# Expert-weight split in the attention phase: work spread over ScalarE, GpSimd, VectorE and DMA, with new semaphores and start-up order

A Trainium2 kernel in raw Bass, reviewed for correctness before it was run.

## The reference

~~~python
import numpy as np
import jax
import jax.numpy as jnp
def _softmax(x, axis=-1):
    return jax.nn.softmax(x, axis=axis)
def _gelu(x):
    return jax.nn.gelu(x, approximate=True)
def _silu(x):
    return jax.nn.silu(x)
def _sigmoid(x):
    return jax.nn.sigmoid(x)
def _layernorm(x, axis=-1, eps=1e-05):
    m = jnp.mean(x, axis=axis, keepdims=True)
    v = jnp.var(x, axis=axis, keepdims=True)
    return (x - m) / jnp.sqrt(v + eps)
def _scatter_add(tgt, idx, src, axis=0):
    return tgt.at[idx].add(src)
def _segment_sum(src, seg, n):
    return jax.ops.segment_sum(src, seg, n)
kernel_name = 'mk_metaformer_d1_conv_nchw768_r4_6ead0f'
def setup_inputs(seed: int=0):
    np.random.seed(seed)
    _w = jnp.asarray
    def _rec_inputs():
        import jax
        import jax.numpy as jnp
        _gk = jax.random.key(seed)
        x = -0.0002221 + 1 * jax.random.normal(jax.random.fold_in(_gk, 1), (8, 192, 16, 16), jnp.float32)
        return x
    x = _rec_inputs()
    def _L0_conv_setup():
        import jax, jax.numpy as jnp
        import numpy as np
        WS = 8
        NH = 12
        DM = 192
        HD = DM // NH
        SCALE = float(HD) ** 0.5
        def _make_rel_coords():
            coords = np.stack(np.meshgrid(np.arange(WS), np.arange(WS), indexing='ij'))
            coords = coords.reshape(2, -1)
            rel = coords[:, :, None] - coords[:, None, :]
            rel = rel.transpose(1, 2, 0) + (WS - 1)
            rel[:, :, 0] *= 2 * WS - 1
            return jnp.asarray(rel.sum(-1), dtype=jnp.int32)
        key = jax.random.key(seed)
        ks = jax.random.split(key, 7)
        B, H, W = (8, 16, 16)
        return {'x': jax.random.normal(ks[0], (B, DM, H, W), dtype=jnp.float32), 'Wq': jax.random.normal(ks[1], (DM, DM), dtype=jnp.float32) * 0.02, 'Wk': jax.random.normal(ks[2], (DM, DM), dtype=jnp.float32) * 0.02, 'Wv': jax.random.normal(ks[3], (DM, DM), dtype=jnp.float32) * 0.02, 'Wo_w': jax.random.normal(ks[4], (DM, DM), dtype=jnp.float32) * 0.02, 'Wo_b': jax.random.normal(ks[5], (DM,), dtype=jnp.float32) * 0.02, 'rel_pos_bias': jax.random.normal(ks[6], (NH, (2 * WS - 1) ** 2), dtype=jnp.float32) * 0.02, 'rel_coords': _make_rel_coords()}
    _L0_conv_all = _L0_conv_setup()
    _L0_conv_in = {k: v for k, v in _L0_conv_all.items() if k in ('Wq', 'Wk', 'Wv', 'Wo_w', 'Wo_b', 'rel_pos_bias', 'rel_coords')}
    del _L0_conv_all
    def _L0_ffn_setup():
        import jax, jax.numpy as jnp
        import numpy as np
        D_MODEL = 192
        D_FF = 768
        N_EXPERTS = 9
        key = jax.random.key(seed)
        ks = jax.random.split(key, 7)
        scale = 0.02
        return {'x': jax.random.normal(ks[0], (2, 256, D_MODEL), jnp.float32), 'Ws': jax.random.normal(ks[1], (D_MODEL, N_EXPERTS), jnp.float32) * scale, 'bs': jnp.zeros((N_EXPERTS,), jnp.float32), 'W1': jax.random.normal(ks[2], (N_EXPERTS, D_MODEL, D_FF), jnp.float32) * scale, 'b1': jnp.zeros((N_EXPERTS, D_FF), jnp.float32), 'W2': jax.random.normal(ks[3], (N_EXPERTS, D_FF, D_MODEL), jnp.float32) * scale, 'b2': jnp.zeros((N_EXPERTS, D_MODEL), jnp.float32)}
    _L0_ffn_all = _L0_ffn_setup()
    _L0_ffn_in = {k: v for k, v in _L0_ffn_all.items() if k in ('Ws', 'bs', 'W1', 'b1', 'W2', 'b2')}
    del _L0_ffn_all
    return {'x': x, 'L0_conv_Wq': _L0_conv_in['Wq'], 'L0_conv_Wk': _L0_conv_in['Wk'], 'L0_conv_Wv': _L0_conv_in['Wv'], 'L0_conv_Wo_w': _L0_conv_in['Wo_w'], 'L0_conv_Wo_b': _L0_conv_in['Wo_b'], 'L0_conv_rel_pos_bias': _L0_conv_in['rel_pos_bias'], 'L0_conv_rel_coords': _L0_conv_in['rel_coords'], 'L0_ffn_Ws': _L0_ffn_in['Ws'], 'L0_ffn_bs': _L0_ffn_in['bs'], 'L0_ffn_W1': _L0_ffn_in['W1'], 'L0_ffn_b1': _L0_ffn_in['b1'], 'L0_ffn_W2': _L0_ffn_in['W2'], 'L0_ffn_b2': _L0_ffn_in['b2']}
def reference(x, L0_conv_Wq, L0_conv_Wk, L0_conv_Wv, L0_conv_Wo_w, L0_conv_Wo_b, L0_conv_rel_pos_bias, L0_conv_rel_coords, L0_ffn_Ws, L0_ffn_bs, L0_ffn_W1, L0_ffn_b1, L0_ffn_W2, L0_ffn_b2):
    import jax
    import jax.numpy as jnp
    def _L0_conv_ref(x, Wq, Wk, Wv, Wo_w, Wo_b, rel_pos_bias, rel_coords):
        import jax, jax.numpy as jnp
        import numpy as np
        WS = 8
        NH = 12
        DM = 192
        HD = DM // NH
        SCALE = float(HD) ** 0.5
        def _make_rel_coords():
            coords = np.stack(np.meshgrid(np.arange(WS), np.arange(WS), indexing='ij'))
            coords = coords.reshape(2, -1)
            rel = coords[:, :, None] - coords[:, None, :]
            rel = rel.transpose(1, 2, 0) + (WS - 1)
            rel[:, :, 0] *= 2 * WS - 1
            return jnp.asarray(rel.sum(-1), dtype=jnp.int32)
        B, C, H, W = x.shape
        nh, nw = (H // WS, W // WS)
        L = WS * WS
        xw = x.reshape(B, C, nh, WS, nw, WS).transpose(0, 2, 4, 3, 5, 1).reshape(B, nh, nw, L, C)
        def proj(Wm):
            y = jnp.einsum('bhwlc,oc->bhwlo', xw, Wm)
            return y.reshape(B, nh, nw, L, NH, HD).transpose(0, 1, 2, 4, 3, 5)
        q, k, v = (proj(Wq), proj(Wk), proj(Wv))
        bias = rel_pos_bias[:, rel_coords]
        attn = jnp.einsum('bhwnld,bhwnmd->bhwnlm', q, k) / SCALE + bias
        p = jax.nn.softmax(attn, axis=-1)
        o = jnp.einsum('bhwnlm,bhwnmd->bhwnld', p, v)
        o = o.reshape(B, nh, nw, NH, WS, WS, HD)
        o = o.transpose(0, 3, 6, 1, 4, 2, 5).reshape(B, C, H, W)
        return jnp.einsum('bchw,oc->bohw', o, Wo_w) + Wo_b[None, :, None, None]
    def _L0_ffn_ref(x, Ws, bs, W1, b1, W2, b2):
        import jax, jax.numpy as jnp
        import numpy as np
        D_MODEL = 192
        D_FF = 768
        N_EXPERTS = 9
        B, S, d = x.shape
        xt = x.reshape(-1, d)
        route_prob = jax.nn.softmax(xt @ Ws + bs, axis=-1)
        p = jnp.max(route_prob, axis=-1)
        routes = jnp.argmax(route_prob, axis=-1)
        h = jax.nn.gelu(jnp.einsum('td,edf->tef', xt, W1) + b1, approximate=False)
        out = jnp.einsum('tef,efd->ted', h, W2) + b2
        common = out[:, 0, :]
        sel = jnp.take_along_axis(out, routes[:, None, None], axis=1)[:, 0, :]
        scaling = (p / jax.lax.stop_gradient(p))[:, None]
        pe = p[:, None]
        final = jnp.where((routes == 0)[:, None], common * scaling, pe * sel + (1.0 - pe) * common)
        return final.reshape(B, S, d)
    def _gn(v, G=32, eps=1e-05):
        B_, C_, H_, W_ = v.shape
        g = v.reshape(B_, G, C_ // G, H_, W_)
        m = jnp.mean(g, axis=(2, 3, 4), keepdims=True)
        s = jnp.var(g, axis=(2, 3, 4), keepdims=True)
        return ((g - m) / jnp.sqrt(s + eps)).reshape(v.shape)
    def _ln_c(v, eps=1e-06):
        m = jnp.mean(v, axis=1, keepdims=True)
        s = jnp.var(v, axis=1, keepdims=True)
        return (v - m) / jnp.sqrt(s + eps)
    def _ln_t(v, eps=1e-05):
        m = jnp.mean(v, axis=-1, keepdims=True)
        s = jnp.var(v, axis=-1, keepdims=True)
        return (v - m) / jnp.sqrt(s + eps)
    def _to_tokens(v):
        B_, C_, H_, W_ = v.shape
        return v.reshape(B_, C_, H_ * W_).transpose(0, 2, 1)
    def _from_tokens(t, like):
        B_, C_, H_, W_ = like.shape
        return t.transpose(0, 2, 1).reshape(B_, C_, H_, W_)
    x = x + _L0_conv_ref(_ln_c(x), L0_conv_Wq, L0_conv_Wk, L0_conv_Wv, L0_conv_Wo_w, L0_conv_Wo_b, L0_conv_rel_pos_bias, L0_conv_rel_coords)
    t = _to_tokens(x)
    t = t + _L0_ffn_ref(_ln_t(t), L0_ffn_Ws, L0_ffn_bs, L0_ffn_W1, L0_ffn_b1, L0_ffn_W2, L0_ffn_b2)
    x = _from_tokens(t, x)
    return x
_drawn_inputs = setup_inputs
def setup_inputs(seed=0):
    import zlib
    import numpy as np
    out = dict(_drawn_inputs(seed))
    spreads = {'L0_ffn_bs': (0.0, 2.0), 'L0_ffn_b1': (0.0, 0.316), 'L0_ffn_b2': (0.0, 0.1)}
    factors = {'L0_conv_Wq': 8.0,
     'L0_conv_Wk': 8.0,
     'L0_conv_Wv': 5.713,
     'L0_conv_Wo_w': 5.68,
     'L0_conv_rel_pos_bias': 8.0,
     'L0_ffn_Ws': 2.694,
     'L0_conv_Wo_b': 5.44}
    for name, (base, spread) in spreads.items():
        noise = np.random.default_rng([zlib.crc32(name.encode()), seed]).standard_normal(out[name].shape)
        drawn = base * np.exp(spread * noise) if base else spread * noise
        out[name] = jnp.asarray(drawn.astype(out[name].dtype))
    for name, factor in factors.items():
        out[name] = (out[name] * factor).astype(out[name].dtype)
    return out
~~~

## The kernel before

This version passed the check below.

Parts that the change does not touch are left out, as marked.

~~~python
from contextlib import ExitStack
import concourse.bass as bass
from concourse import mybir
F32 = mybir.dt.float32
F16 = mybir.dt.float16
I32 = mybir.dt.int32
U32 = mybir.dt.uint32
ALU = mybir.AluOpType
ACT = mybir.ActivationFunctionType
AX = mybir.AxisListType.X
B, C, IMG = 8, 192, 16
WS, NH = 8, 12
HD = C // NH
L = WS * WS
T = 128
NT = B * IMG * IMG // T
TPI = IMG * IMG // T
CH = 96
NE, FF = 9, 768
NF = FF // 128
NR = (NT * T + NE * (T - 1)) // T
TBL = (2 * WS - 1) ** 2
TH = (TBL + 1) // 2
HA = 128 // HD
HC = NH - HA
RC = HC * HD
NP = NH // 2
VW = HD + 1
PASSES = ((0, 0), (0, 1), (1, 0))
SV = 16.0
SF = 64.0
S_SCALE = 1.0 / float(HD) ** 0.5
LC = C - 128
TAIL = 128 - LC
XW = 2 * C + TAIL
KB = LC + 2
ER = 32
HI, MIX, BIAS, LO = range(4)
X_HI, X_LO, X_MIX, X_BIAS = range(4)
PACKED = ((HI, X_HI, 128), (LO, X_HI, 128), (HI, X_LO, 128), (MIX, X_MIX, 128), (BIAS, X_BIAS, KB))
# ... lines 41 to 50 left out
def build(nc, x, Wq, Wk, Wv, Wo_w, Wo_b, rpb, rel, Ws, bs, W1, b1, W2, b2, out):
    xs = nc.dram_tensor("sorted_tokens", (NR * T, 2 * C), F16, kind="Internal").ap()
    ys = nc.dram_tensor("sorted_outputs", (NR * T, C), F32, kind="Internal").ap()
    b1_rows = nc.dram_tensor("b1_rows", (2, NE, FF), F16, kind="Internal").ap()
    bias_by_head = nc.dram_tensor("bias_by_head", (NH, L, L), F32, kind="Internal").ap()
    with ExitStack() as whole:
        def sbw(name, shape, dt):
            return whole.enter_context(nc.sbuf_tensor(name, shape, dt))
        def sem(name):
            return whole.enter_context(nc.semaphore(name))
# ... lines 61 to 84 left out
def attention(nc, g):
# ... lines 86 to 93 left out
    VB = 4
    XI = 2
    HOT_E, WATT_E = NE - 6, NE - 2
    SB = 3
    HP = 32
    LG = L // 4
    with ExitStack() as ctx:
        def sb(name, shape, dt):
            return ctx.enter_context(nc.sbuf_tensor(name, shape, dt))
        def pb(name, cols, dt=F32):
            return ctx.enter_context(nc.psum_tensor(name, [128, cols], dt))
        def sem(name):
            return ctx.enter_context(nc.semaphore(name))
# ... lines 107 to 130 left out
        rden = sb("rden", [128, NH], F32)
        zeros = xhT[:, NT - 2:, :, :].rearrange("p t b n -> p (t b n)")[:, 0:FF]
        HL = L // 2
        idx = [xhl[:, :, :].rearrange("p t c -> p (t c)")[:, 0:2 * HL * L].bitcast(I32),
# ... lines 135 to 138 left out
        b2stage = room[0:2 * ER, 512:512 + C]
        b1stage = room[0:NE, 1024:1024 + FF]
        B1_TILE = 8
        b1hl = xhT[0:NE, B1_TILE:, :, :].rearrange("p t b n -> p (t b n)")[:, 0:2 * FF].rearrange(
            "p (a f) -> p a f", a=2)
        w2flat = w2s[:, :, :, :, :].rearrange("p e a f c -> p (e a f c)")
        per_e = 2 * NF * C
        hot = w2flat[0:TH, HOT_E * per_e:HOT_E * per_e + 2 * L * L].rearrange("p (k l m) -> p k l m", k=2, l=L)
        away = sc[:, :, :].rearrange("p s c -> p (s c)").bitcast(F16)[:, 0:2 * HL * L].rearrange(
# ... lines 148 to 167 left out
        consts0 = sem("consts0")
        consts = sem("consts")
        dve_consts = sem("dve_consts")
        tails_ready = sem("tails_ready")
        wt_mm = sem("wt_mm")
        wt_kept = sem("wt_kept")
        small_hi = sem("small_hi")
        small_lo = sem("small_lo")
        hot_ready = sem("hot_ready")
        bias_mm = sem("bias_mm")
        bias_kept = sem("bias_kept")
        bias_stored = sem("bias_stored")
        away_ready = sem("away_ready")
        bias_ready = sem("bias_ready")
        w1_scaled = sem("w1_scaled")
        w2_scaled = sem("w2_scaled")
        w1_hi = sem("w1_hi")
        w1_low0 = sem("w1_low0")
        w1_zeroed = sem("w1_zeroed")
        b1_parked = sem("b1_parked")
        b1_stored = sem("b1_stored")
        w1_lo = sem("w1_lo")
        w2_hi = sem("w2_hi")
        w2_lo = sem("w2_lo")
        xT_mm = sem("xT_mm")
        x_kept = sem("x_kept")
        stat1 = sem("stat1")
        mv1 = sem("mv1")
        rstd1a = sem("rstd1a")
        rstd1 = sem("rstd1")
        xn_ready = sem("xn_ready")
        xnT_mm = sem("xnT_mm")
        xnT_ready = sem("xnT_ready")
# ... lines 201 to 225 left out
        xh_ready = sem("xh_ready")
        xh_hi = sem("xh_hi")
        xh_lo = sem("xh_lo")
        xhT_mm = sem("xhT_mm")
        xhT_ready = sem("xhT_ready")
        lg_mm = sem("lg_mm")
        lg_kept = sem("lg_kept")
        PE_PROGRAM = (("x_to_tokens", 0), ("project_values", 1), ("weights_to_keys_1", 4),
                      ("output_projection", 5), ("xh_to_channels", 7), ("project", 1), ("scores_0", 2),
                      ("attend", 4), ("logits", 7), ("normed_to_channels", 0), ("scores_1", 1),
                      ("weights_to_keys_0", 3), ("attended_to_channels", 4))
        ACT_PROGRAM = (("keep_x", 0), ("keep_attendedT", 5), ("v_high", 1), ("weightsT_hi_1", 4), ("split", 0),
                       ("keep_queries", 1), ("keep_xhT", 7), ("exponentials", 3), ("xh_high", 6), ("split", 0),
                       ("keep_normedT", 0), ("weightsT_hi_0", 3))
        DVE_PROGRAM = (("statistics_1", 0), ("weightsT_lo_0", 4), ("v_low", 1), ("weightsT_lo_1", 4),
                       ("residual", 5), ("xh", 6), ("normed", 0), ("head_blocks", 1), ("add_bias_0", 2),
                       ("normalise", 4), ("keep_logits", 7), ("add_bias_1", 1), ("row_max", 2))
        POOL_PROGRAM = (("rstd_1", 0), ("softmax_shift", 3), ("split", 0), ("rstd_2", 5), ("xh_low", 6),
                        ("split", 0))
        STEPS = NT + 1 + max(lag for program in (PE_PROGRAM, ACT_PROGRAM, DVE_PROGRAM, POOL_PROGRAM)
                             for _, lag in program)
        FIRST_SCORES = 1
        QUARTERS = 4 * (NE - 1)
        FIRST_SPLIT = 2
        STEPS = max(STEPS, FIRST_SPLIT + QUARTERS // 2)
        BIAS_BANKS = (p_s[:, 0:512], p_s[:, 512:1024])
        SCORE_COLS = (slice(0, HA * L), slice(HA * L, NH * L))
        WINDOW_HEADS = [(w, h) for w in range(2) for h in range(2)]
        def values(w, h):
            return p_v[w * L:(w + 1) * L, 0:C].rearrange("p (n h d) -> p n h d", n=NP, h=2)[:, :, h, :]
        def stages(step, program, functions, split):
            by_name = {f.__name__: f for f in functions}
            quarter = 2 * (step - FIRST_SPLIT)
            for name, lag in program:
                if name == "split":
                    if 0 <= quarter < QUARTERS:
                        split(quarter // 4, (0, 2, 1, 3)[quarter % 4])
                        quarter += 1
                elif 0 <= step - lag < NT:
# ... lines 265 to 272 left out
        def _(sp):
            def packed(stage, weights, loaded):
                sp.dma_start(stage[:, HI, :], weights[0:128]).then_inc(loaded, 16)
                for half in range(2):
                    sp.dma_start(stage[half * LC:(half + 1) * LC, MIX, :], weights[128:C]).then_inc(loaded, 16)
            def image(b):
                if b >= XI:
# ... lines 280 to 299 left out
            packed(wsr, Ws, small_loaded)
            sp.dma_start(wsr[0:LC, BIAS, :], Ws[128:C]).then_inc(small_loaded, 16)
            for place in (LC, LC + 1):
                sp.dma_start(wsr[place:place + 1, BIAS, :], bs.unsqueeze(0)).then_inc(small_loaded, 16)
            sp.dma_start(b1stage, b1).then_inc(small_loaded, 16)
            for half in range(2):
                sp.dma_start(b2stage[half * ER:half * ER + NE, :], b2).then_inc(small_loaded, 16)
            image(1)
            sp.wait_ge(consts0, 7)
            sp.dma_start(w1s[LC:128, :, BIAS, :], zeros[LC:128, :].unsqueeze(1).to_broadcast([128 - LC, NE, FF])
                         ).then_inc(w1_zeroed, 16)
            for e in range(NE):
                if e >= 1:
                    sp.wait_ge(w1_hi, 2 * e)
                    sp.wait_ge(w1_lo, 2 * e)
                packed(w1stage, W1[e], w1_loaded)
                if e >= 1:
                    sp.wait_ge(w2_hi, 2 * e)
                    sp.wait_ge(w2_lo, 2 * e)
                sp.dma_start(w2stage[:, :, :], W2[e].rearrange("(f p) c -> p f c", p=128)).then_inc(w2_loaded, 16)
                if e + 2 < B:
                    image(e + 2)
                if e == 0:
                    bias_to_queries()
                if e == 0:
                    sp.wait_ge(small_lo, 6)
                    sp.wait_ge(w1_zeroed, 16)
                    sp.dma_start(b1_rows.rearrange("a e f -> e a f"), b1hl).then_inc(b1_parked, 16)
                    sp.wait_ge(b1_parked, 16)
                    for half in range(2):
                        sp.dma_start(w1s[LC + half:LC + half + 1, :, BIAS, :], b1_rows[half:half + 1, :, :]
                                     ).then_inc(b1_stored, 16)
            sp.wait_ge(xs_zeroed, 16)
            sp.wait_ge(b1_stored, 16 * 2)
            sp.wait_ge(w1_loaded, 16 * 3 * NE)
            sp.wait_ge(w2_loaded, 16 * NE)
        @block.gpsimd
        def _(pool):
            pool.memset(ident[:, :], 0.0).then_inc(consts0, 1)
            pool.memset(ident16[:, :], 0.0).then_inc(consts0, 1)
            pool.memset(tri[:, :], 1.0).then_inc(consts0, 1)
            pool.memset(mask[:, :], 1.0).then_inc(consts0, 1)
            pool.memset(ltm[:, :, :], 1.0).then_inc(consts0, 1)
            pool.memset(zeros, 0.0).then_inc(consts0, 1)
            pool.memset(minus_half[:, :], -0.5).then_inc(consts0, 1)
            pool.wait_ge(consts0, 7)
            for m in (ident, ident16):
                pool.affine_select(out=m[:, :], in_=m[:, :], compare_op=ALU.not_equal, fill=1.0, base=0,
                                   pattern=[[-1, 128]], channel_multiplier=1).then_inc(consts0, 1)
            pool.affine_select(out=tri[:, :], in_=tri[:, :], compare_op=ALU.is_gt, fill=0.0, base=0,
                               pattern=[[1, 128]], channel_multiplier=-1).then_inc(consts0, 1)
# ... lines 351 to 369 left out
            def softmax_shift(t):
                pool.wait_ge(s_max, t + 1)
                s = sc[:, t % SB, :].rearrange("p (h m) -> p h m", h=NH)
                pool.tensor_tensor(s, s, mx[:, t % 2, :].unsqueeze(2).to_broadcast([128, NH, L]),
                                   ALU.subtract).then_inc(s_sub, 1)
            def inverse_deviation(t, ln, eps, ready, shifted, done):
                r = rstd[:, ln, t % 2:t % 2 + 1]
                pool.wait_ge(ready, t + 1)
                pool.tensor_scalar(r, mv[:, ln, t % 2, 1:2], eps, None, ALU.add).then_inc(shifted, 1)
                pool.wait_ge(shifted, t + 1)
                pool.tensor_tensor(r, r, minus_half[:, :], ALU.pow).then_inc(done, 1)
            def rstd_1(t):
                if t >= 2:
                    pool.wait_ge(xn_ready, t - 1)
                inverse_deviation(t, 0, 1e-6, mv1, rstd1a, rstd1)
            def rstd_2(t):
                if t >= 2:
                    pool.wait_ge(xh_ready, t - 1)
                inverse_deviation(t, 1, 1e-5, mv2, rstd2a, rstd2)
            def xh_low(t):
                pool.wait_ge(xh_hi, t + 1)
                pool.tensor_tensor(xhl[:, t, C:2 * C], xhf[:, :], xhl[:, t, 0:C], ALU.subtract
                                   ).then_inc(xh_lo, 1)
            def split_low(e, k):
                if k < 2:
                    pool.wait_ge(w1_hi, 2 * e + k + 1)
                    c = slice(k * FF // 2, (k + 1) * FF // 2)
                    pool.tensor_tensor(w1s[:, e, LO, c], w1stage[:, HI, c], w1s[:, e, HI, c], ALU.subtract
                                       ).then_inc(w1_low0, 1)
                    pool.wait_ge(w1_low0, 2 * e + k + 1)
                    mix = w1s[LC:128, e, MIX, c]
                    pool.tensor_tensor(mix, w1stage[LC:128, MIX, c], mix, ALU.subtract).then_inc(w1_lo, 1)
                    pool.wait_ge(w1_lo, 2 * e + k + 1)
                else:
                    r = slice((k - 2) * NF // 2, (k - 1) * NF // 2)
                    pool.wait_ge(w2_hi, 2 * e + k - 1)
                    pool.tensor_tensor(w2s[:, e, 1, r, :], w2stage[:, r, :], w2s[:, e, 0, r, :], ALU.subtract
                                       ).then_inc(w2_lo, 1)
            for step in range(STEPS):
                if step == 4:
                    pool.dma_start(xs.rearrange("(j p) c -> p j c", p=T),
                                   zeros[:, 0:2 * C].unsqueeze(1).to_broadcast([128, NR, 2 * C])).then_inc(xs_zeroed, 16)
                stages(step, POOL_PROGRAM, (rstd_1, softmax_shift, rstd_2, xh_low), split_low)
        @block.scalar
        def _(act):
            for i in range(2):
                act.dma_start(idx[i], rel.rearrange("l m -> (l m)")[i * HL * L:(i + 1) * HL * L].unsqueeze(0)
                              .to_broadcast([128, HL * L])).then_inc(idx_loaded[i], 16)
            def keep_weights():
                for m, bank in enumerate((p_qk, p_v, p_t[0], p_t[1])):
                    act.wait_ge(wt_mm, m + 1)
                    act.activation(wT[:, :, m * C:(m + 1) * C] if m < 3 else woT[0:CH, :, :],
                                   bank[0:CH, 0:2 * C].rearrange("p (k o) -> p k o", k=2), ACT.Copy,
                                   scale=SV if m == 2 else 1.0).then_inc(wt_kept, 1)
            def keep_table():
                act.wait_ge(tab_mm, 1)
                act.activation(tab16[:, :, 0, 0:NH], p_s[0:TH, 0:2 * NH].rearrange("p (k h) -> p k h", k=2), ACT.Copy
                               ).then_inc(small_hi, 1)
            def small_weights():
                act.wait_ge(small_loaded, 16 * 10)
                act.activation(ws16[:, HI:BIAS + 1, :], wsr[:, :, :], ACT.Copy, scale=SF).then_inc(small_hi, 1)
                act.activation(b2s[:, :], b2stage[:, :], ACT.Copy, scale=SF).then_inc(small_hi, 1)
                act.activation(b1hl[:, 0, :], b1stage, ACT.Copy, scale=SF).then_inc(small_hi, 1)
            def away_from_row():
                act.wait_ge(consts, 1)
                for i in range(2):
# ... lines 436 to 438 left out
            def keep_bias():
                act.wait_ge(bias_mm, 1)
                for b, bank in enumerate(BIAS_BANKS):
                    act.activation(bias_rows[:, b, :], bank, ACT.Copy).then_inc(bias_kept, 1)
            def keep_x(t):
                act.wait_ge(xT_mm, t + 1)
                act.activation(x2[:, t, :], p_x[:, 0:C], ACT.Copy).then_inc(x_kept, 1)
            def keep_normedT(t):
                act.wait_ge(xnT_mm, t + 1)
# ... lines 448 to 450 left out
                act.activation(xnT[:, t % 2, :, :], p_n[0:CH, 0:2 * T].rearrange("p (k n) -> p k n", k=2),
                               ACT.Copy).then_inc(xnT_ready, 1)
            def keep_queries(t):
                act.wait_ge(qk_mm, t + 1)
                if t >= 2:
                    act.wait_ge(s_mm[0], t - 1)
                    act.wait_ge(s_mm[1], t - 1)
                act.activation(q[:, t % 2, :, :], p_qk[:, 0:2 * T].rearrange("p (c n) -> p c n", c=2), ACT.Copy
                               ).then_inc(q_kept, 1)
                if t == 0:
                    keep_bias()
            def v_high(t):
# ... lines 463 to 465 left out
                for w, h in WINDOW_HEADS:
                    act.activation(v2[h * L:(h + 1) * L, t % VB, 0, w, :, h, 0:HD], values(w, h), ACT.Copy
                                   ).then_inc(v_hi, 1)
            def exponentials(t):
                act.wait_ge(s_sub, t + 1)
                act.activation(sc[:, t % SB, :], sc[:, t % SB, :], ACT.Exp).then_inc(p_ready, 1)
            def weightsT_hi(t, h):
# ... lines 473 to 475 left out
                act.activation(pT[:, t % 2, 0, 3 * h:3 * h + 3, :],
                               p_t[h][:, 0:3 * T].rearrange("p (n q) -> p n q", n=3), ACT.Copy).then_inc(pT_hi[h], 1)
            def weightsT_hi_0(t):
                weightsT_hi(t, 0)
            def weightsT_hi_1(t):
                weightsT_hi(t, 1)
            def keep_attendedT(t):
# ... lines 483 to 485 left out
                act.activation(oT[0:CH, :, :], p_n[0:CH, 0:2 * T].rearrange("p (k n) -> p k n", k=2),
                               ACT.Copy).then_inc(oT_ready, 1)
            def xh_high(t):
                act.wait_ge(xh_ready, t + 1)
                act.activation(xhl[:, t, 0:C], xhf[:, :], ACT.Copy).then_inc(xh_hi, 1)
            def keep_xhT(t):
                act.wait_ge(xhT_mm, t + 1)
                if t == B1_TILE:
                    act.wait_ge(b1_stored, 16 * 2)
                if t == NT - 2:
                    act.wait_ge(xs_zeroed, 16)
                    act.wait_ge(w1_zeroed, 16)
                act.activation(xhT[:, t, :, :], p_n[:, 0:2 * T].bitcast(F16).rearrange("p (b n) -> p b n", b=4),
                               ACT.Copy).then_inc(xhT_ready, 1)
            def split_high(e, k):
                if k < 2:
                    if k == 0:
                        act.wait_ge(w1_loaded, 16 * 3 * (e + 1))
                    c = slice(k * FF // 2, (k + 1) * FF // 2)
                    act.activation(w1stage[:, :, c], w1stage[:, :, c], ACT.Copy, scale=SF).then_inc(w1_scaled, 1)
                    act.wait_ge(w1_scaled, 2 * e + k + 1)
                    act.activation(w1s[0:LC, e, BIAS, c], w1stage[0:LC, MIX, c], ACT.Copy)
                    act.activation(w1s[:, e, HI:MIX + 1, c], w1stage[:, :, c], ACT.Copy).then_inc(w1_hi, 1)
                else:
                    if k == 2:
                        act.wait_ge(w2_loaded, 16 * (e + 1))
                        if e >= HOT_E:
                            act.wait_ge(bias_mm, 1)
                            act.wait_ge(wt_mm, 4)
                    r = slice((k - 2) * NF // 2, (k - 1) * NF // 2)
                    act.activation(w2stage[:, r, :], w2stage[:, r, :], ACT.Copy, scale=SF).then_inc(w2_scaled, 1)
                    act.wait_ge(w2_scaled, 2 * e + k - 1)
                    act.activation(w2s[:, e, 0, r, :], w2stage[:, r, :], ACT.Copy).then_inc(w2_hi, 1)
            away_from_row()
            for step in range(STEPS):
                if step == 1:
                    keep_weights()
                    keep_table()
                if step == 3:
                    small_weights()
                stages(step, ACT_PROGRAM, (keep_x, keep_normedT, keep_queries, v_high, exponentials, weightsT_hi_0,
                                           weightsT_hi_1, keep_attendedT, xh_high, keep_xhT), split_high)
        @block.vector
        def _(dve):
            dve.memset(tab[:, :], 0.0).then_inc(dve_consts, 1)
            dve.memset(wsr[LC:128, BIAS, :], 0.0).then_inc(dve_consts, 1)
            dve.memset(b2stage[:, :], 0.0).then_inc(dve_consts, 1)
            dve.memset(v2[:, :, 0, :, :, :, :], 0.0).then_inc(dve_consts, 1)
            dve.memset(tab16[:, :, :, :], 0.0).then_inc(dve_consts, 1)
# ... lines 535 to 546 left out
            def table_low():
                dve.wait_ge(small_hi, 1)
                dve.tensor_tensor(tab16[:, :, 1, 0:NH], p_s[0:TH, 0:2 * NH].rearrange("p (k h) -> p k h", k=2),
                                  tab16[:, :, 0, 0:NH], ALU.subtract).then_inc(small_lo, 1)
            def small_weights():
                dve.wait_ge(small_hi, 4)
                dve.wait_ge(consts, 1)
                for lo, src, hi in (
                        (ws16[:, LO, :], wsr[:, HI, :], ws16[:, HI, :]),
                        (ws16[LC:128, MIX, :], wsr[LC:128, MIX, :], ws16[LC:128, MIX, :]),
                        (ws16[LC:LC + 1, BIAS, :], wsr[LC:LC + 1, BIAS, :], ws16[LC:LC + 1, BIAS, :]),
                        (b2s[ER:2 * ER, :], b2stage[ER:2 * ER, :], b2s[ER:2 * ER, :]),
                        (b1hl[:, 1, :], b1stage, b1hl[:, 0, :])):
                    dve.scalar_tensor_tensor(out=lo, in0=src, scalar=SF, in1=hi, op0=ALU.mult,
                                             op1=ALU.subtract).then_inc(small_lo, 1)
                dve.tensor_scalar(pid[ER:2 * ER, :], pid[ER:2 * ER, :], float(-ER), None, ALU.add)
            def one_hots():
                for i in range(2):
                    dve.wait_ge(away_ready, i + 1)
                    for k in range(2):
                        dve.tensor_scalar(hot[:, k, i * HL:(i + 1) * HL, :].rearrange("p l m -> p (l m)"),
                                          away[0:TH, i, :], float(k * TH), None, ALU.is_equal).then_inc(hot_ready, 1)
            def normed(t):
                dve.wait_ge(rstd1, t + 1)
                if t >= 1:
                    dve.wait_ge(xnT_mm, t)
                dve.tensor_scalar(xn[:, :], x2[:, t, :], mv[:, 0, t % 2, 0:1], rstd[:, 0, t % 2:t % 2 + 1],
                                  ALU.subtract, ALU.mult).then_inc(xn_ready, 1)
            def statistics_1(t):
                dve.wait_ge(x_kept, t + 1)
                dve.bn_stats(stat[:, 0, t % 2, :], x2[:, t, :]).then_inc(stat1, 1)
                dve.wait_ge(stat1, t + 1)
                dve.bn_aggr(mv[:, 0, t % 2, :], stat[:, 0, t % 2, :]).then_inc(mv1, 1)
            def head_blocks(t):
                dve.wait_ge(qk_mm, t + 1)
                dve.wait_ge(q_kept, t + 1)
# ... lines 583 to 585 left out
                for dst, rows, heads, chunk in ((ka, 128, HA, 2), (kc, RC, HC, 3)):
                    keys = p_qk[0:rows, chunk * T:(chunk + 1) * T].rearrange("p (w m) -> p w m", w=2)
                    shape = [rows, 2, heads, L]
                    blk = dve.tensor_tensor(
                        dst[:, t % 2, :, :, :], keys.unsqueeze(2).to_broadcast(shape),
                        mask[0:rows, 0:heads].unsqueeze(1).unsqueeze(3).to_broadcast(shape), ALU.mult)
                blk.then_inc(kbd_ready, 1)
            def v_low(t):
                dve.wait_ge(v_hi, 4 * t + 4)
                for w, h in WINDOW_HEADS:
                    hi, lo = (v2[h * L:(h + 1) * L, t % VB, a, w, :, h, 0:HD] for a in range(2))
                    dve.tensor_tensor(lo, values(w, h), hi, ALU.subtract).then_inc(v_lo, 1)
            def add_bias(t, h):
                cols = SCORE_COLS[h]
# ... lines 600 to 605 left out
                dve.scalar_tensor_tensor(out=sc[:, t % SB, cols], in0=p_s[:, cols], scalar=S_SCALE,
                                         in1=bias[:, cols], op0=ALU.mult, op1=ALU.add).then_inc(s_biased[h], 1)
            def add_bias_0(t):
                add_bias(t, 0)
            def add_bias_1(t):
                add_bias(t, 1)
            def row_max(t):
                dve.wait_ge(s_biased[0], t + 1)
                dve.wait_ge(s_biased[1], t + 1)
# ... lines 615 to 618 left out
            def weightsT_lo(t, h):
# ... lines 620 to 622 left out
                dve.tensor_tensor(pT[:, t % 2, 1, 3 * h:3 * h + 3, :],
                                  p_t[h][:, 0:3 * T].rearrange("p (n q) -> p n q", n=3),
                                  pT[:, t % 2, 0, 3 * h:3 * h + 3, :], ALU.subtract).then_inc(pT_lo[h], 1)
            def weightsT_lo_0(t):
                weightsT_lo(t, 0)
            def weightsT_lo_1(t):
                weightsT_lo(t, 1)
            def normalise(t):
                dve.wait_ge(pv_mm, t + 1)
                heads = p_v[:, 0:NH * VW].rearrange("p (h d) -> p h d", h=NH)
# ... lines 633 to 638 left out
                dve.tensor_tensor(on[:, :].rearrange("p (h d) -> p h d", h=NH), heads[:, :, 0:HD],
                                  rden[:, :].unsqueeze(2).to_broadcast([128, NH, HD]), ALU.mult).then_inc(o_norm, 1)
            def residual(t):
                dve.wait_ge(wo_mm, t + 1)
                dve.scalar_tensor_tensor(out=x2[:, t, :], in0=p_x[:, 0:C], scalar=1.0, in1=x2[:, t, :],
                                         op0=ALU.mult, op1=ALU.add).then_inc(x2_ready, 1)
                dve.wait_ge(x2_ready, t + 1)
                dve.bn_stats(stat[:, 1, t % 2, :], x2[:, t, :]).then_inc(stat2, 1)
                dve.wait_ge(stat2, t + 1)
                dve.bn_aggr(mv[:, 1, t % 2, :], stat[:, 1, t % 2, :]).then_inc(mv2, 1)
            def xh(t):
                dve.wait_ge(rstd2, t + 1)
                if t >= 1:
                    dve.wait_ge(xh_hi, t)
                    dve.wait_ge(xh_lo, t)
                dve.tensor_scalar(xhf[:, :], x2[:, t, :], mv[:, 1, t % 2, 0:1], rstd[:, 1, t % 2:t % 2 + 1],
                                  ALU.subtract, ALU.mult).then_inc(xh_ready, 1)
            def keep_logits(t):
                dve.wait_ge(lg_mm, t + 1)
                dve.tensor_scalar(lg[:, t, :], p_x[:, 0:NE], 1.0 / SF, None, ALU.mult).then_inc(lg_kept, 1)
            one_hots()
            for step in range(STEPS):
                if step == 1:
                    table_low()
                    more_constants()
                    tails()
                if step == 3:
                    small_weights()
                stages(step, DVE_PROGRAM, (statistics_1, normed, head_blocks, v_low, add_bias_0, add_bias_1, row_max,
                                           weightsT_lo_0, weightsT_lo_1, normalise, residual, xh, keep_logits), None)
        @block.tensor
        def _(pe):
            pe.wait_ge(consts, 1)
            def transpose_weights():
                pe.wait_ge(watt_loaded, 16 * 4)
                for m, bank in enumerate((p_qk, p_v, p_t[0], p_t[1])):
                    for k in range(2):
                        for r in range(2):
                            mm = pe.transpose(bank[0:CH, k * C + r * CH:k * C + (r + 1) * CH],
                                              watt[:, m, r, k * CH:(k + 1) * CH], ident[0:CH, 0:CH])
                    mm.then_inc(wt_mm, 1)
                pe.wait_ge(tab_loaded, 16)
                for k in range(2):
                    mm = pe.transpose(p_s[0:TH, k * NH:(k + 1) * NH], tab[:, k * TH:(k + 1) * TH],
                                      ident[0:NH, 0:NH])
# ... lines 684 to 740 left out
            def scores(t, h):
                pe.wait_ge(q_kept, t + 1)
                pe.wait_ge(kbd_ready, t + 1)
                if t == 0:
                    pe.wait_ge(bias_kept, 2)
                else:
                    pe.wait_ge(s_biased[h], t)
                rows, keys = ((128, ka), (RC, kc))[h]
# ... lines 749 to 811 left out
            P_X_READ = (("x_to_tokens", x_kept, 1), ("output_projection", x2_ready, 1), ("logits", lg_kept, 1))
            P_N_READ = (("normed_to_channels", xnT_ready, 1), ("attended_to_channels", oT_ready, 1),
                        ("xh_to_channels", xhT_ready, 1))
            P_V_READ = (("project_values", v_lo, 4), ("attend", o_norm, 1))
# ... lines 816 to 821 left out
def experts(nc, g):
# ... lines 823 to 827 left out
    HF = NF // 2
    YB, GB, FB = 4, 7, 4
    FIRST = NT // 2 + 1
    TILES = ([("common", t) for t in range(FIRST)] + [("routed", j) for j in range(NR)]
             + [("common", t) for t in range(FIRST, NT)])
    N = len(TILES)
    MIX_STEP = FIRST + NR + 3
# ... lines 835 to 845 left out
    with ExitStack() as ctx:
        def sb(name, shape, dt):
            return ctx.enter_context(nc.sbuf_tensor(name, shape, dt))
        def pb(name):
            return ctx.enter_context(nc.psum_tensor(name, [128, 512], F32))
        def sem(name):
            return ctx.enter_context(nc.semaphore(name))
# ... lines 853 to 906 left out
        def _(pool):
            e = NE - 1
            def last_expert(half):
# ... lines 910 to 919 left out
                mix = w1s[LC:128, e, MIX, c]
                pool.tensor_tensor(mix, w1stage[LC:128, MIX, c], mix, ALU.subtract).then_inc(last_lo, 1)
                pool.wait_ge(last_lo, 3 * half + 3)
            last_expert(0)
# ... lines 924 to 958 left out
        def _(act):
            def hidden(n):
                for h in range(2):
# ... lines 962 to 965 left out
                    act.activation(hp[:, n % 2, 0, HF * h:HF * h + HF, :],
                                   p_h[n % 2][h][:, 0:HF * T].rearrange("p (f t) -> p f t", f=HF), ACT.Gelu,
                                   scale=1.0 / SF).then_inc(h_hi[h], 1)
                    act.activation(hf[:, n % 2, h, :], p_h[n % 2][h][:, 0:HF * T], ACT.Gelu, scale=1.0 / SF
                                   ).then_inc(h_act[h], 1)
            def tokens(j):
# ... lines 972 to 974 left out
                act.activation(tokT[:, j % 2, :, :], p_k[:, 0:2 * T].bitcast(F16).rearrange("p (b n) -> p b n", b=4),
                               ACT.Copy).then_inc(tokT_ready, 1)
            def keep_result(t):
                b = t // TPI
# ... lines 979 to 984 left out
            def last_expert(half):
                e = NE - 1
                c = slice(half * FF // 2, (half + 1) * FF // 2)
                act.activation(w1stage[:, :, c], w1stage[:, :, c], ACT.Copy, scale=SF).then_inc(last_scaled, 1)
                act.wait_ge(last_scaled, 2 * half + 1)
                act.activation(w1s[0:LC, e, BIAS, c], w1stage[0:LC, MIX, c], ACT.Copy)
                act.activation(w1s[:, e, HI:MIX + 1, c], w1stage[:, :, c], ACT.Copy).then_inc(last_hi, 1)
                r = slice(half * NF // 2, (half + 1) * NF // 2)
                act.activation(w2stage[:, r, :], w2stage[:, r, :], ACT.Copy, scale=SF).then_inc(last_scaled, 1)
                act.wait_ge(last_scaled, 2 * half + 2)
                act.activation(w2s[:, e, 0, r, :], w2stage[:, r, :], ACT.Copy).then_inc(last_hi, 1)
            act.wait_ge(ex_in, 1)
            act.activation(ex[:, :, :], ex[:, :, :], ACT.Exp).then_inc(ex_out, 1)
# ... lines 998 to 1010 left out
        def _(dve):
# ... lines 1012 to 1066 left out
            def weights_1(j):
# ... lines 1068 to 1070 left out
                if j >= 2:
                    dve.wait_ge(h_mm[1], routed_at(j - 2) + 1)
                dve.tensor_copy(w1d[:, j % 2, :, :], w1s[:, e, :, :]).then_inc(w1_copied, 1)
                return e
            def weights_2(j, e):
                if j >= 2:
                    dve.wait_ge(y_mm, routed_at(j - 2) + 1)
                dve.tensor_copy(ohd[:, j % 2, :], ohe[:, j:j + 1].to_broadcast([2 * ER, T]))
                dve.tensor_copy(w2d[:, j % 2, :, :, :], w2s[:, e, :, :, :]).then_inc(w2_copied, 1)
            def hidden_lo(n):
                for h in range(2):
# ... lines 1082 to 1084 left out
                    dve.tensor_tensor(hp[:, n % 2, 1, HF * h:HF * h + HF, :],
                                      hf[:, n % 2, h, :].rearrange("p (f t) -> p f t", f=HF),
                                      hp[:, n % 2, 0, HF * h:HF * h + HF, :], ALU.subtract).then_inc(h_lo[h], 1)
            def keep_y(n):
                kind, i = TILES[n]
                dve.wait_ge(y_mm, n + 1)
                if kind == "common":
                    dve.scalar_tensor_tensor(out=x2[:, i, :], in0=p_y[n % 2][:, 0:C], scalar=omp[:, i:i + 1],
                                             in1=x2[:, i, :], op0=ALU.mult, op1=ALU.add).then_inc(y_kept, 1)
                else:
                    if i >= YB:
                        dve.wait_ge(y_stored[i % YB], 16 * (i // YB))
                    dve.tensor_scalar(yo[:, i % YB, :], p_y[n % 2][:, 0:C], 1.0 / SF, None, ALU.mult
                                      ).then_inc(y_kept, 1)
            def mix(t):
                dve.wait_ge(gathered[t % GB], 16 * (t // GB + 1))
                dve.wait_ge(y_kept, common_at(t) + 1)
                if t >= FB:
                    dve.wait_ge(fin_mm, t - FB + 1)
                dve.scalar_tensor_tensor(out=fin[:, t % FB, :], in0=sel[:, t % GB, :], scalar=pmax[:, t:t + 1],
                                         in1=x2[:, t, :], op0=ALU.mult, op1=ALU.add).then_inc(mixed, 1)
            choose_experts()
            probabilities()
# ... lines 1108 to 1205 left out
_INS = ['x', 'L0_conv_Wq', 'L0_conv_Wk', 'L0_conv_Wv', 'L0_conv_Wo_w', 'L0_conv_Wo_b', 'L0_conv_rel_pos_bias',
        'L0_conv_rel_coords', 'L0_ffn_Ws', 'L0_ffn_bs', 'L0_ffn_W1', 'L0_ffn_b1', 'L0_ffn_W2', 'L0_ffn_b2']
_OUTS = [((B, C, IMG, IMG), 'float32')]
def kernel(**inputs):
# ... lines 1210 to 1215 left out
    for name in _INS:
        a = _np.ascontiguousarray(inputs[name])
        arrays[f"in_{name}_dram"] = a
        args.append(nc.dram_tensor(f"in_{name}_dram", a.shape, _mybir.dt.from_np(a.dtype), kind="ExternalInput").ap())
    for i, (shape, dtype) in enumerate(_OUTS):
        dt = _mybir.dt.from_np(_np.dtype(dtype))
        args.append(nc.dram_tensor(f"out_{i}_dram", shape, dt, kind="ExternalOutput").ap())
# ... lines 1223 to 1227 left out
~~~

## The change

While attention runs, the float32 expert weights are scaled by `SF` and split into float16 high and low halves. The change takes work off ScalarE and GpSimd. ScalarE now writes the scaled high halves straight from the staging buffers, rescaling in place only the `HI` block of `w1stage`. VectorE computes the W2 low half and the W1 `MIX` low half with one fused multiply-subtract each, and GpSimd keeps only the W1 `LO` block. The copy of the tail rows into the `BIAS` block becomes a DMA on the sync queue, counted by `tail_copied`.

~~~diff
--- before.py
+++ after.py
@@ -179,11 +179,11 @@
         bias_stored = sem("bias_stored")
         away_ready = sem("away_ready")
         bias_ready = sem("bias_ready")
         w1_scaled = sem("w1_scaled")
-        w2_scaled = sem("w2_scaled")
+        tail_copied = sem("tail_copied")
+        w1_mix_lo = sem("w1_mix_lo")
         w1_hi = sem("w1_hi")
-        w1_low0 = sem("w1_low0")
         w1_zeroed = sem("w1_zeroed")
         b1_parked = sem("b1_parked")
         b1_stored = sem("b1_stored")
         w1_lo = sem("w1_lo")
@@ -237,10 +237,10 @@
         ACT_PROGRAM = (("keep_x", 0), ("keep_attendedT", 5), ("v_high", 1), ("weightsT_hi_1", 4), ("split", 0),
                        ("keep_queries", 1), ("keep_xhT", 7), ("exponentials", 3), ("xh_high", 6), ("split", 0),
                        ("keep_normedT", 0), ("weightsT_hi_0", 3))
         DVE_PROGRAM = (("statistics_1", 0), ("weightsT_lo_0", 4), ("v_low", 1), ("weightsT_lo_1", 4),
-                       ("residual", 5), ("xh", 6), ("normed", 0), ("head_blocks", 1), ("add_bias_0", 2),
-                       ("normalise", 4), ("keep_logits", 7), ("add_bias_1", 1), ("row_max", 2))
+                       ("residual", 5), ("split", 0), ("xh", 6), ("normed", 0), ("head_blocks", 1), ("add_bias_0", 2),
+                       ("normalise", 4), ("keep_logits", 7), ("add_bias_1", 1), ("row_max", 2), ("split", 0))
         POOL_PROGRAM = (("rstd_1", 0), ("softmax_shift", 3), ("split", 0), ("rstd_2", 5), ("xh_low", 6),
                         ("split", 0))
         STEPS = NT + 1 + max(lag for program in (PE_PROGRAM, ACT_PROGRAM, DVE_PROGRAM, POOL_PROGRAM)
                              for _, lag in program)
@@ -311,15 +311,19 @@
             for e in range(NE):
                 if e >= 1:
                     sp.wait_ge(w1_hi, 2 * e)
                     sp.wait_ge(w1_lo, 2 * e)
+                    sp.wait_ge(w1_mix_lo, 2 * e)
                 packed(w1stage, W1[e], w1_loaded)
                 if e >= 1:
                     sp.wait_ge(w2_hi, 2 * e)
                     sp.wait_ge(w2_lo, 2 * e)
                 sp.dma_start(w2stage[:, :, :], W2[e].rearrange("(f p) c -> p f c", p=128)).then_inc(w2_loaded, 16)
                 if e + 2 < B:
                     image(e + 2)
+                if e < NE - 1:
+                    sp.wait_ge(w1_hi, 2 * e + 2)
+                    sp.dma_start(w1s[0:LC, e, BIAS, :], w1s[0:LC, e, MIX, :]).then_inc(tail_copied, 16)
                 if e == 0:
                     bias_to_queries()
                 if e == 0:
                     sp.wait_ge(small_lo, 6)
@@ -331,8 +335,9 @@
                                      ).then_inc(b1_stored, 16)
             sp.wait_ge(xs_zeroed, 16)
             sp.wait_ge(b1_stored, 16 * 2)
             sp.wait_ge(w1_loaded, 16 * 3 * NE)
+            sp.wait_ge(tail_copied, 16 * (NE - 1))
             sp.wait_ge(w2_loaded, 16 * NE)
         @block.gpsimd
         def _(pool):
             pool.memset(ident[:, :], 0.0).then_inc(consts0, 1)
@@ -391,21 +396,12 @@
                 pool.tensor_tensor(xhl[:, t, C:2 * C], xhf[:, :], xhl[:, t, 0:C], ALU.subtract
                                    ).then_inc(xh_lo, 1)
             def split_low(e, k):
                 if k < 2:
-                    pool.wait_ge(w1_hi, 2 * e + k + 1)
+                    pool.wait_ge(w1_scaled, 2 * e + k + 1)
                     c = slice(k * FF // 2, (k + 1) * FF // 2)
                     pool.tensor_tensor(w1s[:, e, LO, c], w1stage[:, HI, c], w1s[:, e, HI, c], ALU.subtract
-                                       ).then_inc(w1_low0, 1)
-                    pool.wait_ge(w1_low0, 2 * e + k + 1)
-                    mix = w1s[LC:128, e, MIX, c]
-                    pool.tensor_tensor(mix, w1stage[LC:128, MIX, c], mix, ALU.subtract).then_inc(w1_lo, 1)
-                    pool.wait_ge(w1_lo, 2 * e + k + 1)
-                else:
-                    r = slice((k - 2) * NF // 2, (k - 1) * NF // 2)
-                    pool.wait_ge(w2_hi, 2 * e + k - 1)
-                    pool.tensor_tensor(w2s[:, e, 1, r, :], w2stage[:, r, :], w2s[:, e, 0, r, :], ALU.subtract
-                                       ).then_inc(w2_lo, 1)
+                                       ).then_inc(w1_lo, 1)
             for step in range(STEPS):
                 if step == 4:
                     pool.dma_start(xs.rearrange("(j p) c -> p j c", p=T),
                                    zeros[:, 0:2 * C].unsqueeze(1).to_broadcast([128, NR, 2 * C])).then_inc(xs_zeroed, 16)
@@ -501,23 +497,19 @@
                 if k < 2:
                     if k == 0:
                         act.wait_ge(w1_loaded, 16 * 3 * (e + 1))
                     c = slice(k * FF // 2, (k + 1) * FF // 2)
-                    act.activation(w1stage[:, :, c], w1stage[:, :, c], ACT.Copy, scale=SF).then_inc(w1_scaled, 1)
-                    act.wait_ge(w1_scaled, 2 * e + k + 1)
-                    act.activation(w1s[0:LC, e, BIAS, c], w1stage[0:LC, MIX, c], ACT.Copy)
-                    act.activation(w1s[:, e, HI:MIX + 1, c], w1stage[:, :, c], ACT.Copy).then_inc(w1_hi, 1)
+                    act.activation(w1s[:, e, HI:MIX + 1, c], w1stage[:, :, c], ACT.Copy, scale=SF).then_inc(w1_hi, 1)
+                    act.wait_ge(w1_hi, 2 * e + k + 1)
+                    act.activation(w1stage[:, HI, c], w1stage[:, HI, c], ACT.Copy, scale=SF).then_inc(w1_scaled, 1)
                 else:
                     if k == 2:
                         act.wait_ge(w2_loaded, 16 * (e + 1))
                         if e >= HOT_E:
                             act.wait_ge(bias_mm, 1)
                             act.wait_ge(wt_mm, 4)
                     r = slice((k - 2) * NF // 2, (k - 1) * NF // 2)
-                    act.activation(w2stage[:, r, :], w2stage[:, r, :], ACT.Copy, scale=SF).then_inc(w2_scaled, 1)
-                    act.wait_ge(w2_scaled, 2 * e + k - 1)
-                    act.activation(w2s[:, e, 0, r, :], w2stage[:, r, :], ACT.Copy).then_inc(w2_hi, 1)
-            away_from_row()
+                    act.activation(w2s[:, e, 0, r, :], w2stage[:, r, :], ACT.Copy, scale=SF).then_inc(w2_hi, 1)
             for step in range(STEPS):
                 if step == 1:
                     keep_weights()
                     keep_table()
@@ -652,8 +644,21 @@
                     dve.wait_ge(xh_hi, t)
                     dve.wait_ge(xh_lo, t)
                 dve.tensor_scalar(xhf[:, :], x2[:, t, :], mv[:, 1, t % 2, 0:1], rstd[:, 1, t % 2:t % 2 + 1],
                                   ALU.subtract, ALU.mult).then_inc(xh_ready, 1)
+            def split_low(e, k):
+                if k < 2:
+                    dve.wait_ge(w1_hi, 2 * e + k + 1)
+                    c = slice(k * FF // 2, (k + 1) * FF // 2)
+                    mix = w1s[LC:128, e, MIX, c]
+                    dve.scalar_tensor_tensor(out=mix, in0=w1stage[LC:128, MIX, c], scalar=SF, in1=mix, op0=ALU.mult,
+                                             op1=ALU.subtract).then_inc(w1_mix_lo, 1)
+                else:
+                    r = slice((k - 2) * NF // 2, (k - 1) * NF // 2)
+                    dve.wait_ge(w2_hi, 2 * e + k - 1)
+                    dve.scalar_tensor_tensor(out=w2s[:, e, 1, r, :], in0=w2stage[:, r, :], scalar=SF,
+                                             in1=w2s[:, e, 0, r, :], op0=ALU.mult, op1=ALU.subtract
+                                             ).then_inc(w2_lo, 1)
             def keep_logits(t):
                 dve.wait_ge(lg_mm, t + 1)
                 dve.tensor_scalar(lg[:, t, :], p_x[:, 0:NE], 1.0 / SF, None, ALU.mult).then_inc(lg_kept, 1)
             one_hots()
@@ -664,9 +669,9 @@
                     tails()
                 if step == 3:
                     small_weights()
                 stages(step, DVE_PROGRAM, (statistics_1, normed, head_blocks, v_low, add_bias_0, add_bias_1, row_max,
-                                           weightsT_lo_0, weightsT_lo_1, normalise, residual, xh, keep_logits), None)
+                                           weightsT_lo_0, weightsT_lo_1, normalise, residual, xh, keep_logits), split_low)
         @block.tensor
         def _(pe):
             pe.wait_ge(consts, 1)
             def transpose_weights():
~~~

## The check

The check is the build for the chip, then a run in the instruction-level simulator with its race detector on. The run must end, and the outputs must be finite and agree with the reference within bounds. The ways it can end:

A. it passes
B. a data race: two accesses to the same memory (SBUF, PSUM or DRAM) that nothing orders, a PSUM bank conflict among them
C. a semaphore race: a wait that different increments can meet, or an increment or clear that is not ordered with a wait and can change what the wait sees
D. deadlock or hang: instructions wait on each other for ever, whether the build finds the cycle, the simulator stops, or the run times out
E. NaN or inf turns up in an output or on the way
F. wrong values: finite, but they differ from the reference by more than the check allows
G. a read of memory that was never written or still holds another tile's data, or an access out of bounds
H. the build refuses the kernel: no space, an operand or instruction that the hardware rules do not allow, or a check of the builder such as low-precision accumulation
I. the chip stops the program with an error

## The review, before the run

**Start-up order, the riskiest area.** VectorE calls `one_hots()` before its step loop, and that function begins with `dve.wait_ge(away_ready, i + 1)`. The visible producer side is ScalarE's `away_from_row()`, which waits for `consts` and loops `for i in range(2)`. The old ScalarE program called it just before `for step in range(STEPS)`. The diff deletes that line and adds no call elsewhere. The three hidden lines of its body must hold the increments, since no shown code of another engine touches `away_ready`.

So `away_ready` stays at 0 and VectorE waits for 1.
- `hot_ready` never rises, so the bias matmuls that use `hot` cannot start.
- `statistics_1(0)` never runs, so `mv1` stays 0 and GpSimd stops in `rstd_1(0)`.
- `normed(0)` never runs, so ScalarE stops in step 0 at `keep_normedT(0)` on `xnT_mm`.
- ScalarE never reaches its first split at `FIRST_SPLIT = 2`, so `w1_hi` stays 0 and the sync queue cannot get past `sp.wait_ge(w1_hi, 2 * e + 2)`.

No engine can move. None of the new split arithmetic has run by then, so a data race there cannot come first.

**Second doubtful place: the new sync wait at e = 0.** `sp.wait_ge(w1_hi, 2 * e + 2)` stands before `bias_to_queries()`. With quarter order (0, 2, 1, 3), `w1_hi` reaches 2 only in ScalarE's step 3. ScalarE must first pass `keep_normedT(2)` in step 2, which needs `normed(2)` from VectorE's step 2. VectorE's step 1 contains `add_bias_1(0)`, which must wait for the loaded bias; its waits are among the left-out lines. That bias comes from `bias_to_queries()`, now behind the `w1_hi` wait. Sync waits on ScalarE, ScalarE on VectorE, VectorE on sync. Restoring the deleted call would probably still leave this cycle. The DMA for e = 0 should follow `bias_to_queries()`.

**`w1stage`: safe.** ScalarE writes `HI:MIX+1` of `w1s`, waits for its own `w1_hi`, then rescales `w1stage[:, HI, c]`. GpSimd waits for `w1_scaled` at `2e+k+1`. VectorE reads only the unscaled `MIX` rows and applies `SF` itself. The reload waits for `w1_hi`, `w1_lo` and `w1_mix_lo`, each at `2*e`; each gains two per expert. `w1_lo` implies that the in-place scale finished.

**`w2stage`: safe.** It is now read-only between loads. The reload waits for `w2_hi` and `w2_lo` at `2*e`, and both gain two per expert.

**`w1s` BIAS and MIX: safe.** The DMA reads partitions 0 to 63 of `MIX` after both high halves. VectorE overwrites only partitions 64 to 127. The zero fill and b1 rows start at partition 64, so they are disjoint from the DMA's destination.

**Counts: safe.** `tail_copied` gets eight DMAs of 16 and is awaited at `16 * (NE - 1)`. The ninth expert keeps its own code and semaphores in the later phase.

**Overlay of `hot` on `w2s`: safe.** ScalarE still waits for `bias_mm` and `wt_mm` from `HOT_E` on, and VectorE's low write follows `w2_hi`.

**Step interleave: safe on its own.** VectorE's two splits per step wait on ScalarE's splits of the same step. What ScalarE needs before them comes from earlier VectorE work, apart from the bias cycle above.

**Numerics and operands: safe.** `SF` is 64, a power of two, so the fused multiply-subtract gives the same low half. The two SBUF inputs of each new VectorE instruction start at the same partition, which fits the Trainium skill's "VectorE: DVE Perf Modes" advice on quadrants.

Least trusted: the ScalarE program start, where `away_from_row()` is no longer called while `one_hots()` still waits for it.

A 2%, B 2%, C 1%, D 92%, E 0.5%, F 1%, G 1%, H 0.5%, I 0%.

Forecast: D.

## The result

The version deadlocked.

~~~text
DeadlockException: Deadlock detected!
simulate(): machine quiescent with 68 timeline(s) still parked — deadlock:
  core 0 I-1077: parked on SemWait { wait: SyncWait { sync_type: semaphore, id: 123, ant_name: Some("away_ready"), wait_mode: sem_ge_imm, wait_value: Some(1), wait_reg: None }, receive_overhead_ns: 7 }
  core 0 I-1078: parked on DeviceAcquire { device: Engine { engine: DVE, component: WAIT_STAGE }, role: OTHER, parts: DeviceParts { mask: 65535, mode: 0 } }
  core 0 I-1080: parked on DeviceAcquire { device: Engine { engine: DVE, component: WAIT_STAGE }, role: OTHER, parts: DeviceParts { mask: 65535, mode: 0 } }
  core 0 I-1081: parked on DeviceAcquire { device: Engine { engine: DVE, component: WAIT_STAGE }, role: OTHER, parts: DeviceParts { mask: 65535, mode: 0 } }
  core 0 I-1083: parked on DeviceAcquire { device: Engine { engine: DVE, component: WAIT_STAGE }, role: OTHER, parts: DeviceParts { mask: 65535, mode: 0 } }
  core 0 I-1085: parked on DeviceAcquire { device: Engine { engine: DVE, component: WAIT_STAGE }, role: OTHER, parts: DeviceParts { mask: 65535, mode: 0 } }
  core 0 I-1087: parked on DeviceAcquire { device: Engine { engine: DVE, component: WAIT_STAGE }, role: OTHER, parts: DeviceParts { mask: 65535, mode: 0 } }
  core 0 I-1089: parked on DeviceAcquire { device: Engine { engine: DVE, component: WAIT_STAGE }, role: OTHER, parts: DeviceParts { mask: 65535, mode: 0 } }
  core 0 I-1090: parked on DeviceAcquire { device: Engine { engine: DVE, component: WAIT_STAGE }, role: OTHER, parts: DeviceParts { mask: 65535, mode: 0 } }
  core 0 I-1095: parked on DeviceAcquire { device: Engine { engine: DVE, component: ISSUE_QUEUE }, role: OTHER, parts: DeviceParts { mask: 65535, mode: 0 } }
  core 0 I-2012: parked on DeviceAcquire { device: Engine { engine: PE, component: WAIT_STAGE }, role: OTHER, parts: DeviceParts { mask: 65535, mode: 0 } }
  core 0 I-2012: parked on SemWait { wait: SyncWait { sync_type: semaphore, id: 141, ant_name: Some("xn_ready"), wait_mode: sem_ge_imm, wait_value: Some(1), wait_reg: None }, receive_overhead_ns: 29 }
  core 0 I-2013: parked on DeviceAcquire { device: Engine { engine: PE, component: WAIT_STAGE }, role: OTHER, parts: DeviceParts { mask: 65535, mode: 0 } }
  core 0 I-2015: parked on DeviceAcquire { device: Engine { engine: PE, component: WAIT_STAGE }, role: OTHER, parts: DeviceParts { mask: 65535, mode: 0 } }
  core 0 I-2016: parked on DeviceAcquire { device: Engine { engine: PE, component: WAIT_STAGE }, role: OTHER, parts: DeviceParts { 
~~~

## The repair

A later version passed the same check. Against the failing version:

~~~diff
--- before.py
+++ after.py
@@ -307,28 +307,26 @@
             image(1)
             sp.wait_ge(consts0, 7)
             sp.dma_start(w1s[LC:128, :, BIAS, :], zeros[LC:128, :].unsqueeze(1).to_broadcast([128 - LC, NE, FF])
                          ).then_inc(w1_zeroed, 16)
             for e in range(NE):
                 if e >= 1:
                     sp.wait_ge(w1_hi, 2 * e)
                     sp.wait_ge(w1_lo, 2 * e)
                     sp.wait_ge(w1_mix_lo, 2 * e)
+                    sp.dma_start(w1s[0:LC, e - 1, BIAS, :], w1s[0:LC, e - 1, MIX, :]).then_inc(tail_copied, 16)
                 packed(w1stage, W1[e], w1_loaded)
                 if e >= 1:
                     sp.wait_ge(w2_hi, 2 * e)
                     sp.wait_ge(w2_lo, 2 * e)
                 sp.dma_start(w2stage[:, :, :], W2[e].rearrange("(f p) c -> p f c", p=128)).then_inc(w2_loaded, 16)
                 if e + 2 < B:
                     image(e + 2)
-                if e < NE - 1:
-                    sp.wait_ge(w1_hi, 2 * e + 2)
-                    sp.dma_start(w1s[0:LC, e, BIAS, :], w1s[0:LC, e, MIX, :]).then_inc(tail_copied, 16)
                 if e == 0:
                     bias_to_queries()
                 if e == 0:
                     sp.wait_ge(small_lo, 6)
                     sp.wait_ge(w1_zeroed, 16)
                     sp.dma_start(b1_rows.rearrange("a e f -> e a f"), b1hl).then_inc(b1_parked, 16)
                     sp.wait_ge(b1_parked, 16)
                     for half in range(2):
                         sp.dma_start(w1s[LC + half:LC + half + 1, :, BIAS, :], b1_rows[half:half + 1, :, :]
@@ -503,18 +501,19 @@
                     act.activation(w1stage[:, HI, c], w1stage[:, HI, c], ACT.Copy, scale=SF).then_inc(w1_scaled, 1)
                 else:
                     if k == 2:
                         act.wait_ge(w2_loaded, 16 * (e + 1))
                         if e >= HOT_E:
                             act.wait_ge(bias_mm, 1)
                             act.wait_ge(wt_mm, 4)
                     r = slice((k - 2) * NF // 2, (k - 1) * NF // 2)
                     act.activation(w2s[:, e, 0, r, :], w2stage[:, r, :], ACT.Copy, scale=SF).then_inc(w2_hi, 1)
+            away_from_row()
             for step in range(STEPS):
                 if step == 1:
                     keep_weights()
                     keep_table()
                 if step == 3:
                     small_weights()
                 stages(step, ACT_PROGRAM, (keep_x, keep_normedT, keep_queries, v_high, exponentials, weightsT_hi_0,
                                            weightsT_hi_1, keep_attendedT, xh_high, keep_xhT), split_high)
         @block.vector
~~~

## Which parts matter

Each of these was run through the same check:

- only the part of the repair at lines 316 to 316 (from `packed(w1stage, W1[e], w1_loaded)`) of the failing version: deadlocked, as before
- only the part of the repair at lines 323 to 325 (from `if e < NE - 1:`) of the failing version: deadlocked, as before
- only the part of the repair at lines 512 to 512 (from `for step in range(STEPS):`) of the failing version: deadlocked, as before
- the repair without its part at lines 316 to 316 (from `packed(w1stage, W1[e], w1_loaded)`) of the failing version: deadlocked, as before
- the repair without its part at lines 323 to 325 (from `if e < NE - 1:`) of the failing version: deadlocked, as before
- the repair without its part at lines 512 to 512 (from `for step in range(STEPS):`) of the failing version: deadlocked, as before

## Why

The failing version holds two deadlocks, and the tool's message shows the first.

**The lost call.** On VectorE, `one_hots()` stands before the step loop and begins with `dve.wait_ge(away_ready, i + 1)`, which is 1 on its first trip. The shown code that fits as its producer is `away_from_row()` on ScalarE. The change deleted the one call to it, which stood just before ScalarE's step loop. The definition remained, but an uncalled function emits no instruction, so `away_ready` stayed at 0.

The tool reports I-1077 parked on `away_ready` with `wait_value: Some(1)`, and the VectorE instructions listed after it parked for the engine's wait stage or issue queue. VectorE never enters step 0, so `normed(0)` never raises `xn_ready`. The listed PE wait on `xn_ready` of 1 follows from that.

**The early sync wait.** In trip e = 0 the sync queue has, in order, the weight loads, `image(2)`, `sp.wait_ge(w1_hi, 2 * e + 2)` (a wait for 2), the tail DMA, and then `bias_to_queries()`. ScalarE raises `w1_hi` once for k = 0 and once for k = 1. With two quarters a step in the order (0, 2, 1, 3), k = 0 falls in step 2 and k = 1 in step 3. Between them, at the end of step 2, stands `keep_normedT(2)`, which waits for `xnT_mm` of 3. That needs `normed(2)` in VectorE's step 2, and VectorE's step 1 contains `add_bias_1(0)`.

If `add_bias_1(0)` waits for the loaded bias, the cycle closes: sync waits for ScalarE, ScalarE for PE and VectorE, and VectorE for the bias load behind the sync wait. `w1_hi` would stop at 1. The waits in `add_bias` and the body of `bias_to_queries` are left out, so that link is inferred.

**What the repair does.**
- Line 512 restores `away_from_row()`. Alone it still deadlocks, and the repair without it deadlocks, so it is necessary and not enough.
- Lines 323 to 325 remove the early wait and DMA. The repair without this removal deadlocks although the call is back. There `tail_copied` would only be raised too often, so its final `sem_ge` wait is not the obstacle. This supports the second cycle.
- Line 316 issues the same copy one trip later, for expert `e - 1`, after the existing wait for `w1_hi` of `2 * e`. Trips 1 to 8 give eight increments of 16, which meet `sp.wait_ge(tail_copied, 16 * (NE - 1))` = 128. Without line 316 nothing raises `tail_copied`, and by the code that wait never ends. It replaces the removed DMA and cures no fault by itself.

All three parts are needed together. They cure the fault: a producer exists again, and sync no longer holds the bias transfer behind ScalarE's later work. The rest of the change, the fused subtracts, the `w1_scaled` order and the VectorE splits, stayed in the passing version and did not cause the failure.

The messages of the partial runs are not printed, so where each of them parked is read from the code.

## On a chip

A chip would hang too: the code leaves an in-order engine waiting for a semaphore that nothing raises. The Trainium skill's "Debugging Trainium Hangs" lists an unsatisfiable set of semaphore waits as a cause of kernel hangs.

## The review in hindsight

The review's forecast and its main cause were right. The deciding step was to treat the deleted line `away_from_row()` as the loss of a producer: "The diff deletes that line and adds no call elsewhere", set against the wait at the head of `one_hots()`. The tool names exactly that semaphore and value.

It did not stop at the first cause. It counted that `w1_hi` reaches 2 only in ScalarE's step 3, while `bias_to_queries()` sits behind that wait, and said that restoring the call alone "would probably still leave this cycle". The run with only line 512 and the run without lines 323 to 325 both deadlocked, which agrees. It also marked the waits of `add_bias` as left out.

Its suggested cure, putting the e = 0 DMA after `bias_to_queries()`, differs from the repair, which moves the copy for every expert to the next trip. The suggestion was not run.

## What to carry to other kernels

When a change rewrites a function and the line beside it goes too, list every semaphore that the removed line's callee raises and find the remaining call for each wait on it. A defined but uncalled producer looks complete in the source.

When a wait is added to a queue that only issues DMAs, go through everything behind it in program order. The Trainium skill's "DMA: Bandwidth & Descriptors" says the issuing sequencer does the waiting, so a late semaphore also holds back unrelated loads that the semaphore's own producer may need. After finding one deadlock, go on looking, since here restoring the lost call alone still deadlocked.
